# A change to a kernel

A Trainium2 kernel in raw Bass. Each change is traced through the code before it is run; then its result is given, and at the end why.

## The inputs

From the reference program:

~~~python
kernel_name = 'mk_decoder_postln_d1_seqx_r4_37e981'
~~~

The reference program's inputs, by name, type and shape:

~~~text
x: float32 [16, 128, 256]
ctx_512: float32 [16, 128, 128]
itok_BxS2xS_0_7: int32 [16, 128, 128]
L0_attn_W_q: float32 [512, 256]
L0_attn_W_k: float32 [512, 256]
L0_attn_W_v: float32 [256, 256]
L0_attn_W_alpha_w: float32 [512, 256]
L0_attn_W_alpha_b: float32 [512]
L0_attn_W_o: float32 [256, 256]
L0_xattn_proj_in: float32 [8, 512, 256]
L0_xattn_proj_out: float32 [8, 256, 512]
L0_ffn_w1_w: float32 [1024, 256]
L0_ffn_w1_s: float32 [1024]
L0_ffn_w2_w: float32 [1024, 256]
L0_ffn_w2_s: float32 [1024]
L0_ffn_h1_w: float32 [1024, 1024]
L0_ffn_h1_s: float32 [1024]
L0_ffn_h2_w: float32 [1024, 1024]
L0_ffn_h2_s: float32 [1024]
L0_ffn_w3_w: float32 [256, 1024]
L0_ffn_w3_s: float32 [256]
~~~

## The kernel

This version passes the check below. Parts that the changes do not touch are left out, as marked.

~~~python
import math
from contextlib import ExitStack
import numpy as np
import concourse.bass as bass
from concourse import mybir
F32 = mybir.dt.float32
F32R = mybir.dt.float32r
I32 = mybir.dt.int32
ALU = mybir.AluOpType
ACT = mybir.ActivationFunctionType
AX_X = mybir.AxisListType.X
RMAX = bass.bass_isa.ReduceOp.max
P = 128
B, S, D = 16, 128, 256
H, DH = 8, 64
HD = H * DH
E, DX = 8, 512
F = 1024
DC, XC, FC = D // P, DX // P, F // P
J = 4
G = B // J
N = J * S
# ... lines 23 to 30 left out
PIECES = WF // PIECE
assert S == P and B * H == P and WF % PIECE == 0 and PIECES == 2 * (2 * 8 + 6)
def decoder_kernel(nc, x, xT, wproj, wo, alpha_b, ctx, itok, wx, wffn, ffn_s, w3_s, out):
    with ExitStack() as stack:
# ... lines 35 to 45 left out
        def sem(name):
            return stack.enter_context(nc.semaphore(name))
# ... lines 48 to 54 left out
        gates, ident, scales, neq = small("gates", [B, E]), small("ident", [P]), small("scales", [4, FC]), small("neq", [PIECES])
        expert_no = small("expert_no", [E])
        bn, mv, var_eps = small("bn", [J, 6]), small("mv", [J, 2]), small("var_eps", [J])
# ... lines 58 to 84 left out
        bT, aT, mT, decT, betT, eT, rT, BT, AT, B_tok, val = (
# ... lines 86 to 92 left out
        decay = at("decay", o_w + 71680, [J, H * S])
# ... lines 94 to 96 left out
        xn = at("xn", o_w + 24576, [J, D])
# ... lines 98 to 106 left out
        xf_hi, xf_wide = both("xf_hi", o_xh, [DC, N])
        xf_lo = at_r("xf_lo", o_xh + 4096, [DC, N])
# ... lines 109 to 118 left out
        bank = [stack.enter_context(nc.psum_tensor(f"bank{i}", [P, 512], F32)) for i in range(8)]
# ... lines 120 to 142 left out
        s_al_out = sem("al_out")
        s_v_out = sem("v_out")
# ... lines 145 to 157 left out
        s_A_ok = sem("A_ok")
        s_B_T = sem("B_T")
        s_BtokOK = sem("BtokOK")
# ... lines 161 to 164 left out
        s_flag_ok = sem("flag_ok")
        s_attn_ready = sem("attn_ready")
        s_fall_v = sem("fall_v")
        s_fall_vin = sem("fall_vin")
        s_fall_step = sem("fall_step")
        s_fall_chain = sem("fall_chain")
        s_fall_r = sem("fall_r")
        s_fall_rin = sem("fall_rin")
# ... lines 173 to 178 stand in the diff
        s_Mlo_ok = sem("Mlo_ok")
        s_vlo_ok = sem("vlo_ok")
        s_y_mm = sem("y_mm")
# ... lines 182 to 184 left out
        s_res_ok = sem("res_ok")
        s_bn_tick = sem("bn_tick")
        s_bn_ok = sem("bn_ok")
        s_mv_ok = sem("mv_ok")
        s_ve_ok = sem("ve_ok")
        s_rstd_ok = sem("rstd_ok")
        s_xn_ok = sem("xn_ok")
# ... lines 192 to 199 left out
        s_gated_ok = sem("gated_ok")
# ... lines 201 to 211 left out
        s_f_rstd = sem("f_rstd")
        s_f_xn = sem("f_xn")
        s_f_keep = sem("f_keep")
# ... lines 215 to 220 stand in the diff
        s_f_hf = sem("f_hf")
        s_f_hi = sem("f_hi")
        s_f_lo = sem("f_lo")
        s_e_y = sem("e_y")
        s_e_mul = sem("e_mul")
# ... lines 226 to 232 left out
        abc_in = [sem(f"abc_in{j}") for j in range(J)]
# ... lines 234 to 237 left out
        def groups(eng, body, *more):
            with eng.Fori(0, G - 1) as g:
                body(g, False, *more)
            body(G - 1, True, *more)
        def steps(eng, step, *more):
            step(-1, False, True, True, *more)
            with eng.Fori(0, G - 2) as g:
                step(g, True, True, True, *more)
            step(G - 2, True, True, False, *more)
            step(G - 1, True, False, False, *more)
        def pairs_of_experts(eng, body):
# ... lines 249 to 254 stand in the diff
            sp_.dma_start(v_dram.rearrange("b t d -> t b d"), v_sb[:, :, :]).then_inc(s_fall_v, 16)
            sp_.wait_ge(s_fall_v, 16)
            with sp_.Fori(0, S) as t:
                sp_.wait_ge(s_fall_step, t + 1)
                sp_.dma_start(v_now[:, :], v_dram[:, bass.ds(t, 1), :].rearrange("b o d -> b (o d)").unsqueeze(1).to_broadcast([B, H, D])
# ... lines 260 to 263 left out
            with sp_.Fori(0, B) as b:
                sp_.wait_ge(s_fall_sum, b + 1)
                sp_.dma_start(r_heads[:, :, :], r_dram[bass.ds(b * H, H)].rearrange("h t d -> t h d")).then_inc(s_fall_rin, 16)
            sp_.wait_ge(s_fall_sum, B + 1)
# ... lines 268 to 273 stand in the diff
            dve.memset(r_now[:, :], 0.0)
            with dve.Fori(0, S) as t:
                a_t, b_t = AT[:, bass.ds(t, 1)], BT[:, bass.ds(t, 1)]
                dve.wait_ge(s_fall_vin, t * 16 + 16)
                dve.tensor_scalar(n_now[:, :], v_now[:, :], b_t, None, ALU.mult).then_inc(s_fall_step, 1)
                dve.wait_ge(s_fall_step, t + 2)
                dve.scalar_tensor_tensor(out=raw_now[:, :], in0=r_now[:, :], scalar=a_t, in1=n_now[:, :],
                                         op0=ALU.mult, op1=ALU.add)
                dve.scalar_tensor_tensor(out=mx_now[:, :], in0=r_now[:, :], scalar=a_t, in1=n_now[:, :],
                                         op0=ALU.mult, op1=ALU.max)
                dve.scalar_tensor_tensor(out=sg_now[:, :], in0=r_now[:, :], scalar=a_t, in1=n_now[:, :],
                                         op0=ALU.mult, op1=ALU.min).then_inc(s_fall_chain, 1)
                dve.wait_ge(s_fall_chain, t * 4 + 1)
                dve.scalar_tensor_tensor(out=mx_now[:, :], in0=sg_now[:, :], scalar=-1.0, in1=mx_now[:, :],
                                         op0=ALU.mult, op1=ALU.max).then_inc(s_fall_chain, 1)
                dve.wait_ge(s_fall_chain, t * 4 + 2)
                dve.tensor_scalar(sg_now[:, :], raw_now[:, :], 0.0, 2.0, ALU.is_ge, ALU.mult).then_inc(s_fall_chain, 1)
                dve.wait_ge(s_fall_chain, t * 4 + 3)
                dve.scalar_tensor_tensor(out=sg_now[:, :], in0=sg_now[:, :], scalar=1.0, in1=mx_now[:, :],
                                         op0=ALU.subtract, op1=ALU.mult).then_inc(s_fall_chain, 1)
                dve.wait_ge(s_fall_chain, t * 4 + 4)
                dve.wait_ge(s_fall_rin, t * 16 + 16)
                dve.scalar_tensor_tensor(out=r_now[:, :], in0=sg_now[:, :], scalar=EPS, in1=raw_now[:, :],
                                         op0=ALU.mult, op1=ALU.add).then_inc(s_fall_r, 1)
# ... lines 298 to 307 stand in the diff
                c0, n = COLS[name]
                sp_.dma_start(wp_raw[:, :, c0:c0 + n], wproj[:, :, c0:c0 + n]).then_inc(wp_in[i], 16)
                if i == 0:
                    sp_.dma_start(x0T[:, 0:J], xT[:, 0:J]).then_inc(s_x0T_in, 16)
                if i == 2:
                    sp_.dma_start(bias_b[:, :], alpha_b.partition_broadcast(P)).then_inc(s_bias_in, 16)
            for g in range(G):
                a, b = slice(J * g, J * g + J), slice(J * g + J, J * g + 2 * J)
# ... lines 316 to 319 left out
                if g < G - 1:
# ... lines 321 to 328 left out
            sp_.wait_ge(s_A_ok, 1)
            sp_.dma_start(a_dram, AT[:, :]).then_inc(s_A_out, 16)
            sp_.wait_ge(s_flag_ok, 1)
# ... lines 332 to 336 left out
                sp_.nop()
            def decays(g):
                for j in range(J):
# ... lines 340 to 346 stand in the diff
                sp_.dma_start(wx_raw[:, e, IN], wx[bass.ds(expert, 1), :, IN].rearrange("e p w -> p (e w)")).then_inc(wx_in[e][0], 16)
                sp_.wait_ge(s_down_mm, (units + 2) * J)
                sp_.dma_start(wx_raw[:, e, OUT], wx[bass.ds(expert, 1), :, OUT].rearrange("e p w -> p (e w)")).then_inc(wx_in[e][1], 16)
            load_expert(0, 2, 7)
            sp_.wait_ge(s_M_ok, B + J)
            sp_.dma_start(ctx_sb[:, :, :], ctx).then_inc(s_gate_again, 16)
            sp_.dma_start(itok_sb[:, :, :], itok).then_inc(s_gate_again, 16)
            def pair(p, last):
                for u in range(8):
                    if not last or u < 6:
# ... lines 357 to 365 left out
            sp_.wait_ge(s_up_mm, E * G * XC)
            sp_.dma_start(s3_b[:, :], w3_s.partition_broadcast(P)).then_inc(s_s3_in, 16)
# ... lines 368 to 380 left out
        def _(pool):
# ... lines 382 to 395 left out
            def project(g, last):
                for j in range(J):
# ... lines 398 to 400 left out
                    pool.tensor_tensor(qk[:, j % 2], q_sb[:, j % 2], k_sb[:, j % 2], ALU.mult).then_inc(s_qk_ok, 1)
# ... lines 402 to 405 left out
            def expert_low(e, n):
                for c in range(4):
                    pool.wait_ge(s_wxhi_ok, n * 4 + c + 1)
                    a = slice(c * WX // 4, (c + 1) * WX // 4)
                    pool.tensor_tensor(wx_lo[:, e, a], wx_raw[:, e, a], wx_hi[:, e, a].bitcast(F32), ALU.subtract).then_inc(s_wxlo_ok, 1)
            expert_low(0, 0)
            def start(g, j):
                pool.wait_ge(s_M_ok, g * J + j + 1)
                pool.tensor_tensor(decay[:, j].rearrange("p (h s) -> p h s", h=H), ident[:, :].unsqueeze(1).to_broadcast([P, H, S]),
                                   B_tok[:, bass.ds((g * J + j) * H, H)].unsqueeze(2).to_broadcast([P, H, S]),
                                   ALU.mult).then_inc(s_start_ok, 1)
            def halves_v(g):
                for j in range(J):
                    pool.wait_ge(s_vhi_ok, g * J + j + 1)
                    pool.tensor_tensor(vs_lo[:, j], v_sb[:, bass.ds(g * J + j, 1)].rearrange("p o d -> p (o d)"), vs_hi[:, j].bitcast(F32),
                                       ALU.subtract).then_inc(s_vlo_ok, 1)
            def halves_M(g):
                for j in range(J):
                    pool.wait_ge(s_Mhi_ok, g * J + j + 1)
                    pool.tensor_tensor(M_lo[:, j], M_f[:, j], M_hi[:, j].bitcast(F32), ALU.subtract).then_inc(s_Mlo_ok, 1)
            def root(g):
                pool.wait_ge(s_ve_ok, g + 1)
                pool.tensor_tensor(rstd[:, :], var_eps[:, :], neghalf[:, :], ALU.pow).then_inc(s_rstd_ok, 1)
            def step(g, units, back, front):
# ... lines 430 to 447 stand in the diff
            expert_low(0, 2)
            def pair(p, last):
                expert_low(1, p * 2 + 1)
                if not last:
# ... lines 452 to 458 left out
            pool.partition_all_reduce(wide_all[:, :], wide_col[:, :], P, RMAX).then_inc(s_wide_a, 1)
            pool.wait_ge(s_wide_f, 1)
            wide = pool.value_load(wide_flag[0:1, 0:1], min_val=0, max_val=1)
            def ffn(g, last, exact):
                if exact:
                    for n in range(3 * FC):
                        pool.wait_ge(s_f_hi, g * 3 * FC + n + 1)
                        dst, hi = [(ha_lo, ha_hi), (hb_lo, hb_hi), (ha_lo, ha_hi)][n // FC]
                        pool.tensor_tensor(dst[:, n % FC], hf[:, n % 3], hi[:, n % FC].bitcast(F32), ALU.subtract).then_inc(s_f_lo, 1)
# ... lines 468 to 479 left out
        def _(act):
# ... lines 481 to 494 left out
            def project(g, last):
                for j in range(J):
# ... lines 497 to 499 left out
                    act.activation(q_sb[:, r], bank[r * 3][:, :], ACT.Copy).then_inc(s_q_out, 1)
                    act.wait_ge(s_k_mm, t + 1)
                    act.activation(k_sb[:, r], bank[r * 3 + 1][:, :], ACT.Copy).then_inc(s_k_out, 1)
                    act.wait_ge(s_al_out, t + 3)
# ... lines 504 to 509 left out
                    if not last:
# ... lines 511 to 513 left out
                    act.wait_ge(s_v_out, t + 3)
# ... lines 515 to 518 left out
            def expert_high(e, n):
                for c in range(4):
                    if c % 2 == 0:
                        act.wait_ge(wx_in[e][c // 2], n // 2 * 16 + 16 if isinstance(n, int) else (n - e) * 8 + 16)
                    a = slice(c * WX // 4, (c + 1) * WX // 4)
                    act.activation(wx_hi[:, e, a], wx_raw[:, e, a], ACT.Copy).then_inc(s_wxhi_ok, 1)
            expert_high(0, 0)
            act.wait_ge(s_wo_in, 16)
            act.activation(wo_hi[:, :, :], wo_raw[:, :, :], ACT.Copy).then_inc(s_wo_hi_ok, 1)
            act.wait_ge(s_tab_d, 2)
            act.activation(decT[:, :], decT[:, :], ACT.Exp).then_inc(s_tab_exp, 1)
            act.activation(betT[:, :], betT[:, :], ACT.Exp).then_inc(s_tab_exp, 1)
            act.wait_ge(s_attn_ready, 1)
            def halves_v(g):
                for j in range(J):
                    act.wait_ge(s_y_mm, g * J + j + 1)
                    act.activation(vs_hi[:, j], v_sb[:, bass.ds(g * J + j, 1)].rearrange("p o d -> p (o d)"), ACT.Copy).then_inc(s_vhi_ok, 1)
            def half_M(g, j):
                act.wait_ge(s_M_ok, g * J + j + 1 + J)
                act.activation(M_hi[:, j], M_f[:, j], ACT.Copy).then_inc(s_Mhi_ok, 1)
            def halves_y(g):
                for j in range(J):
                    act.wait_ge(s_y_mm, g * J + j + 1 + J)
                    act.wait_ge(s_o_mm, g * J + j + 1)
                    act.activation(yT_hi[:, j], bank[4 + j][:, 0:D].rearrange("p (c s) -> p c s", c=DC), ACT.Copy).then_inc(s_yhi_ok, 1)
            def keep_x(g):
                for j in range(J):
                    act.wait_ge(s_xn_ok, g * J + j + 1)
                    act.activation(x_tok[:, bass.ds(g * J + j, 1)].rearrange("p o d -> p (o d)"), xn[:, j], ACT.Copy).then_inc(s_xkeep_ok, 1)
            def halves_x(g):
                for j in range(J):
                    act.wait_ge(s_xT_mm, g * J + j + 1)
                    act.activation(xT_hi[:, :, bass.ds((g * J + j) * S, S)], bank[4 + j][:, 0:D].rearrange("p (c s) -> p c s", c=DC),
                                   ACT.Copy).then_inc(s_xThi_ok, 1)
            def relu(unit, place, c):
                act.wait_ge(s_up_mm, unit * XC + c + 1)
                act.wait_ge(s_down_mm, (unit + 1) * J)
                act.activation(hx_hi[:, place, c], bank[c % 2][:, :], ACT.Relu).then_inc(s_relu_ok, 1)
            def step(g, units, back, front):
                for c in range(XC):
                    if units:
                        relu(g * 2, 0, c)
                    if c == 1 and back:
# ... lines 562 to 573 stand in the diff
                if back:
                    halves_x(g + 1)
                if front:
                    for j in range(2 if units else 0, J):
                        half_M(g + 2, j)
            halves_v(0)
            for j in range(J):
                half_M(0, j)
            steps(act, step)
            expert_high(0, 2)
            def keep(n0):
# ... lines 585 to 590 stand in the diff
                        relu(p * 8 + u, u % 2, c)
                    if u == 1:
                        expert_high(1, p * 2 + 1)
                    if u == 5 and not last:
# ... lines 595 to 609 stand in the diff
                    act.wait_ge(s_f_mm, (g * 3 * FC + n) + 1)
                    if layer == 0:
                        act.wait_ge(s_f_hf, g * FC + m + 3)
                        act.activation(silu[:, m % 2], bank[2 * (m % 4)][:, :], ACT.Silu, scale=scales[:, 0, m:m + 1]).then_inc(s_f_silu, 1)
                    else:
                        b = bank[m % 4]
                        if exact:
                            act.wait_ge(s_f_lo, g * 3 * FC + n + 1)
                            act.activation(hf[:, n % 3], b[:, :], ACT.Gelu, scale=scales[:, 1 + layer, m:m + 1]).then_inc(s_l_out, 1)
                        else:
                            dst = [hb_wide, ha_wide][layer - 1]
                            act.activation(dst[:, m], b[:, :], ACT.Gelu, scale=scales[:, 1 + layer, m:m + 1]).then_inc(s_l_out, 1)
                    if n == 2 * FC - 1 and not last:
# ... lines 623 to 633 stand in the diff
        def _(pe):
            def product(dst, pairs, inc=None):
                for n, (a, b) in enumerate(pairs):
                    mm = pe.matmul(dst, a, b, start=(n == 0), stop=(n == len(pairs) - 1))
                if inc is not None:
                    mm.then_inc(inc, 1)
                return mm
            def three(a_hi, a_lo, b_hi, b_lo):
                return [(a_hi, b_hi), (a_hi, b_lo), (a_lo, b_hi)]
            def project(g, last):
                for j in range(J):
                    t, r = g * J + j, j % 2
                    pe.wait_ge(s_xs_lo_ok, t + 1)
                    for n, name in enumerate("qkav"):
                        c0, cn = COLS[name]
                        pe.wait_ge(s_wp_lo_ok, n + 1)
                        pe.wait_ge((s_q_out, s_k_out, s_al_out, s_v_out)[n], t + 1)
                        dst = bank[6 + r][:, 0:D] if name == "v" else bank[r * 3 + n][:, :]
                        product(dst, [pair for c in range(DC) for pair in three(
# ... lines 653 to 656 left out
            pe.wait_ge(s_sp_ok, B + 2)
            pe.wait_ge(s_b_red, B + 2)
            pe.wait_ge(s_q_out, B + 2)
            pe.wait_ge(s_k_out, B + 2)
            pe.transpose(bank[0][:, 0:P], b_tok[:, :, :].rearrange("p b h -> p (b h)"), ident[:, :]).then_inc(s_ba_T, 1)
            pe.transpose(bank[1][:, 0:P], a_tok[:, :, :].rearrange("p b h -> p (b h)"), ident[:, :]).then_inc(s_ba_T, 1)
            pe.wait_ge(s_chain, 8)
            pe.transpose(bank[2][:, 0:P], BT[:, :], ident[:, :]).then_inc(s_B_T, 1)
            pe.wait_ge(s_extremes_ok, 1)
# ... lines 666 to 671 stand in the diff
                for j in range(J):
                    t = g * J + j
                    pe.wait_ge(s_Mlo_ok, t + 1)
                    pe.wait_ge(s_vlo_ok, t + 1)
                    pe.wait_ge(s_xTlo_ok, t + 1)
                    for c in range(DC):
                        a = slice(c * P, c * P + P)
                        mm = product(bank[4 + j][:, a], three(vs_hi[:, j, a], vs_lo[:, j, a], M_hi[:, j], M_lo[:, j]))
                    mm.then_inc(s_y_mm, 1)
            def projected(g):
                for j in range(J):
                    t = g * J + j
                    pe.wait_ge(s_ylo_ok, t + 1)
                    pe.wait_ge(s_res_ok, t + 1)
                    product(bank[4 + j][:, D:2 * D], [pair for c in range(DC) for pair in three(
                        yT_hi[:, j, c], yT_lo[:, j, c], wo_hi[:, c], wo_lo[:, c])], s_o_mm)
            def turned(g):
                for j in range(J):
                    pe.wait_ge(s_xn_ok, g * J + j + 1)
                    pe.transpose(bank[4 + j][:, 0:P], xn[:, j, 0:P], ident[:, :])
                    pe.transpose(bank[4 + j][:, P:2 * P], xn[:, j, P:2 * P], ident[:, :]).then_inc(s_xT_mm, 1)
            def up(unit, e, g, c, expert):
# ... lines 694 to 699 left out
                a, cols = slice(c * P, c * P + P), bass.ds(g * N, N)
                product(bank[c % 2][:, :], [pair for i in range(DC) for pair in three(
                    wi_hi[:, i, a], wi_lo[:, i, a], xT_hi[:, i, cols], xT_lo[:, i, cols])], s_up_mm)
            def down(unit, place, e, j, expert):
# ... lines 704 to 709 left out
                for c in range(XC):
                    if j == 0:
                        pe.wait_ge(s_hlo_ok, unit * XC + c + 1 + 2)
                    for i, (x_, w_) in enumerate(three(hx_hi[:, place, c, a], hx_lo[:, place, c, a], wo_h[:, c], wo_l[:, c])):
                        mm = pe.matmul(bank[2 + j % 2][:, 0:D], x_, w_, start=(c == 0 and i == 0), stop=(c == XC - 1 and i == 2))
                mm.then_inc(s_down_mm, 1)
            def step(g, units, back, front):
# ... lines 717 to 727 left out
                if back:
                    turned(g + 1)
                if units:
                    for j in range(J):
                        down(g * 2 + 1, 1, 1, j, 1)
            pe.sem_inc(s_y_mm, J)
            pe.sem_inc(s_o_mm, J)
            pe.sem_inc(s_down_mm, 2 * J)
            steps(pe, step)
            def norm2_T(n0):
                for j in range(J):
                    pe.wait_ge(s_f_xn, n0 + j + 1)
                    pe.transpose(bank[4 + j][:, 0:P], xn2[:, j, 0:P], ident[:, :])
                    pe.transpose(bank[4 + j][:, P:2 * P], xn2[:, j, P:2 * P], ident[:, :]).then_inc(s_f_T, 1)
            def pair(p, last):
# ... lines 743 to 751 stand in the diff
            pairs_of_experts(pe, pair)
            pe.wait_ge(s_wide_f, 1)
            wide = pe.value_load(wide_flag[0:1, 0:1], min_val=0, max_val=1)
            W1, W2, H1, H2, W3 = 0, DC * F, 2 * DC * F, 2 * DC * F + FC * F, 2 * DC * F + 2 * FC * F
            def ffn(g, last, exact):
                wf = wf_hi if exact else wf_raw
                x_parts = [xf_hi, xf_lo] if exact else [xf_wide]
                a_parts = [ha_hi, ha_lo] if exact else [ha_wide]
                b_parts = [hb_hi, hb_lo] if exact else [hb_wide]
                pe.wait_ge(s_f_xlo if exact else s_f_xhi, g * J + J)
                for m in range(FC):
                    r = 2 * (m % 4)
                    if m == 2:
                        pe.wait_ge(s_e_mul, g * J + 1)
                    for o, b in ((W1, r), (W2, r + 1)):
                        pe.wait_ge(s_f_hf, g * FC + m + 1)
                        mm = product(bank[b][:, :], [(wf[:, o + c * F + m * P:o + c * F + m * P + P], part[:, c])
                                                     for c in range(DC) for part in x_parts])
                    mm.then_inc(s_f_mm, 1)
                for layer, (o, parts) in enumerate(((H1, a_parts), (H2, b_parts))):
                    for m in range(FC):
                        n = (layer + 1) * FC + m
                        if m < 4:
                            pe.wait_ge(s_f_hf, g * FC + FC - 2 + 4) if layer == 0 else pe.wait_ge(s_l_out, (g * 2 + layer) * FC - 4 + m + 1)
                        else:
                            pe.wait_ge(s_l_out, (g * 2 + layer) * FC + m - 4 + 1)
                        for k in range(FC):
                            if m == 0:
                                if exact:
                                    pe.wait_ge(s_f_lo, g * 3 * FC + layer * FC + k + 4)
                                elif layer == 0:
                                    pe.wait_ge(s_f_hf, g * FC + k + 1 + 4)
                                else:
                                    pe.wait_ge(s_l_out, g * 2 * FC + k + 1)
                            for i, part in enumerate(parts):
                                mm = pe.matmul(bank[m % 4][:, :], wf[:, o + k * F + m * P:o + k * F + m * P + P], part[:, k],
                                               start=(k == 0 and i == 0), stop=(k == FC - 1 and i == len(parts) - 1))
                        mm.then_inc(s_f_mm, 1)
                    if layer == 0 and not last:
                        norm2_T((g + 1) * J)
                if not last:
                    pe.wait_ge(s_f_xlo if exact else s_f_xhi, (g + 2) * J)
                for pair in ((0, 1), (2, 3)):
                    for k in range(FC):
                        if pair[0] == 0:
                            pe.wait_ge(s_f_lo, g * 3 * FC + 2 * FC + k + 4) if exact else pe.wait_ge(s_l_out, g * 2 * FC + FC + k + 1)
                        for j in pair:
                            a = slice(j * S, j * S + S)
                            for i, part in enumerate(a_parts):
                                mm = pe.matmul(bank[4 + j][:, 0:D], part[:, k, a], wf[:, W3 + k * D:W3 + k * D + D],
                                               start=(k == 0 and i == 0), stop=(k == FC - 1 and i == len(a_parts) - 1))
                            if k == FC - 1:
# ... lines 804 to 809 stand in the diff
                groups(pe, ffn, True)
                pe.nop()
        @block.vector
        def _(dve):
            dve.sem_inc(s_al_out, 2)
            dve.sem_inc(s_v_out, 2)
            dve.sem_inc(s_b_red, 2)
# ... lines 817 to 822 stand in the diff
                dve.tensor_tensor(wp_lo[:, :, c0:c0 + cn], wp_raw[:, :, c0:c0 + cn], wp_hi[:, :, c0:c0 + cn].bitcast(F32),
                                  ALU.subtract).then_inc(s_wp_lo_ok, 1)
            dve.wait_ge(s_bias_in, 16)
            dve.wait_ge(s_const_ok, 2)
            def gate(b, e, scratch):
                dve.scalar_tensor_tensor(
                    out=scratch, in0=itok_sb[:, bass.ds(b, 1)].rearrange("p b k -> p (b k)"), scalar=expert_no[:, bass.ds(e, 1)],
                    in1=ctx_sb[:, bass.ds(b, 1)].rearrange("p b k -> p (b k)"), op0=ALU.is_equal, op1=ALU.mult,
                    accum_out=gates[:, bass.ds(b, 1), bass.ds(e, 1)].rearrange("p b e -> p (b e)"))
            def project(g, last):
                for j in range(J):
# ... lines 834 to 836 left out
                    dve.tensor_tensor(al[:, r], bank[r * 3 + 2][:, :], bias_b[:, :], ALU.add).then_inc(s_al_out, 1)
                    dve.wait_ge(s_v_mm, t + 1)
                    dve.tensor_scalar(sgn[:, :], bank[6 + r][:, 0:D], 0.0, 2 * EPS, ALU.is_ge, ALU.mult).then_inc(s_sgn_ok, 1)
                    dve.wait_ge(s_sgn_ok, t + 1)
                    dve.scalar_tensor_tensor(out=v_sb[:, bass.ds(t, 1)].rearrange("p o d -> p (o d)"), in0=sgn[:, :], scalar=EPS,
                                             in1=bank[6 + r][:, 0:D], op0=ALU.subtract, op1=ALU.add).then_inc(s_v_out, 1)
                    dve.wait_ge(s_qk_ok, t + 3)
                    dve.tensor_reduce(b_tok[:, bass.ds(t, 1)].rearrange("p o h -> p (o h)"), qk[:, r].rearrange("p (h d) -> p h d", h=H),
                                      AX_X, ALU.add).then_inc(s_b_red, 1)
# ... lines 846 to 848 left out
                    dve.scalar_tensor_tensor(out=sp[:, r], in0=al[:, r], scalar=0.0, in1=sp[:, r], op0=ALU.max,
                                             op1=ALU.add).then_inc(s_sp_sum, 1)
# ... lines 851 to 872 left out
            dve.tensor_tensor(wo_lo[:, :, :], wo_raw[:, :, :], wo_hi[:, :, :].bitcast(F32), ALU.subtract).then_inc(s_wo_lo_ok, 1)
# ... lines 874 to 880 left out
            dve.tensor_tensor(AT[:, :], AT[:, :], rT[:, :], ALU.mult).then_inc(s_A_ok, 1)
            dve.tensor_reduce(extremes[:, 2:3], BT[:, :], AX_X, ALU.min)
            dve.wait_ge(s_A_ok, 1)
            dve.tensor_reduce(extremes[:, 0:1], AT[:, :], AX_X, ALU.max).then_inc(s_extremes_ok, 1)
            dve.wait_ge(s_B_T, 1)
            dve.tensor_copy(B_tok[:, :], bank[2][:, 0:S]).then_inc(s_BtokOK, 1)
            dve.wait_ge(s_extremes_T, 1)
            rows = bank[3][0:1, 0:3 * P].rearrange("o (i n) -> o i n", i=3)
            dve.tensor_reduce(extreme[0:1, 0:2], rows[:, 0:2], AX_X, ALU.max)
            link(dve.tensor_reduce(extreme[0:1, 2:3], rows[:, 2], AX_X, ALU.min))
            dve.tensor_scalar(products[0:1, 0:1], extreme[0:1, 0:1], extreme[0:1, 1:2], None, ALU.mult)
            link(dve.tensor_scalar(products[0:1, 1:2], extreme[0:1, 2:3], EPS / 2.02, None, ALU.mult))
            dve.tensor_tensor(flag[0:1, :], products[0:1, 0:1], products[0:1, 1:2], ALU.is_gt).then_inc(s_flag_ok, 1)
            dve.wait_ge(s_flag_ok, 1)
            dve.wait_ge(s_BtokOK, 1)
            stepwise = dve.value_load(flag[0:1, 0:1], min_val=0, max_val=1)
            with dve.If(stepwise > 0):
                step_path(dve)
                dve.nop()
            with dve.Else():
# ... lines 901 to 910 stand in the diff
                for j in range(J):
                    if have is not None:
# ... lines 913 to 918 stand in the diff
                    dve.bn_aggr(mv[:, j], bn[:, j]).then_inc(means, 1)
                dve.wait_ge(means, n0 + J)
                dve.tensor_scalar(var_eps[:, :], mv[:, :, 1], LN_EPS, None, ALU.add).then_inc(var, 1)
            def norm_apply(row, dst, g, root, normed):
                dve.wait_ge(root, g + 1)
# ... lines 924 to 930 stand in the diff
                dve.wait_ge(s_scan_ok, g * J + j + 1 + J)
                dve.tensor_reduce(M_f[:, j], decay[:, j].rearrange("p (h s) -> p s h", h=H), AX_X, ALU.add).then_inc(s_M_ok, 1)
            def halves_y(g):
                for j in range(J):
                    dve.wait_ge(s_yhi_ok, g * J + j + 1)
                    dve.tensor_tensor(yT_lo[:, j], bank[4 + j][:, 0:D].rearrange("p (c s) -> p c s", c=DC), yT_hi[:, j].bitcast(F32),
                                      ALU.subtract).then_inc(s_ylo_ok, 1)
            def group_row(g, j):
                return x_tok[:, bass.ds(g * J + j, 1)].rearrange("p o d -> p (o d)")
            def residual(g):
# ... lines 941 to 947 stand in the diff
                    cols = bass.ds((g * J + j) * S, S)
                    dve.tensor_tensor(xT_lo[:, :, cols], bank[4 + j][:, 0:D].rearrange("p (c s) -> p c s", c=DC),
                                      xT_hi[:, :, cols].bitcast(F32), ALU.subtract).then_inc(s_xTlo_ok, 1)
            def low(unit, place, c):
                dve.wait_ge(s_relu_ok, unit * XC + c + 1)
                dve.scalar_tensor_tensor(out=hx_lo[:, place, c], in0=bank[c % 2][:, :], scalar=0.0, in1=hx_hi[:, place, c].bitcast(F32),
                                         op0=ALU.max, op1=ALU.subtract).then_inc(s_hlo_ok, 1)
            def gated(unit, g, j, expert):
                dve.wait_ge(s_down_mm, unit * J + j + 1 + 2 * J)
                dve.wait_ge(s_gated_ok, unit * J + j + 1)
                gate = gates[:, bass.ds(g * J + j, 1), bass.ds(expert, 1)].rearrange("p b e -> p (b e)")
                dve.scalar_tensor_tensor(out=group_row(g, j), in0=bank[2 + j % 2][:, 0:D], scalar=gate, in1=group_row(g, j),
                                         op0=ALU.mult, op1=ALU.add).then_inc(s_gated_ok, 1)
            def step(g, units, back, front):
                for c in range(XC):
                    if units:
                        low(g * 2, 0, c)
                    if c == 1 and back:
                        halves_y(g + 1)
                    if c in (0, 2) and front:
                        scan(g + 2, c // 2)
                if back:
                    residual(g + 1)
                if front:
# ... lines 972 to 998 stand in the diff
            steps(dve, step)
            def take_piece(p, u, i):
                n = ((p - 1) * 8 + u) * 2 + i
# ... lines 1002 to 1004 left out
                dve.scalar_tensor_tensor(out=stage[:, i], in0=stage[:, i], scalar=1.0, in1=wf_hi[:, bass.ds(n * PIECE, PIECE)].bitcast(F32),
                                         op0=ALU.mult, op1=ALU.not_equal, accum_out=neq[:, bass.ds(n, 1)]).then_inc(s_stage_used, 1)
            def norm2_stats(n0):
# ... lines 1008 to 1013 stand in the diff
                for u in range(8):
# ... lines 1015 to 1020 stand in the diff
                        if not last:
                            gate(u * 2 + c // 2, p * 2 + 2 + c % 2, masked_late[:, c])
                    if u == 5 and last:
                        dve.wait_ge(s_stage_used, PIECES + 2)
                        dve.tensor_reduce(wide_col[:, :], neq[:, :], AX_X, ALU.max).then_inc(s_wide_c, 1)
                        norm2_stats(0)
                    if u == 6 and last:
                        norm2_apply(0, 0)
                        dve.wait_ge(s_wide_a, 1)
# ... lines 1030 to 1045 stand in the diff
            dve.wait_ge(s_small_in, 16)
            def ffn(g, last, exact):
                for n in range(3 * FC):
                    layer, m = divmod(n, FC)
                    dst = [ha_hi, hb_hi, ha_hi][layer]
                    if layer == 0:
                        dve.wait_ge(s_f_silu, g * FC + m + 1)
                        if exact:
                            dve.wait_ge(s_f_lo, g * 3 * FC + n + 1)
# ... lines 1055 to 1057 left out
                        dve.scalar_tensor_tensor(out=o, in0=bank[2 * (m % 4) + 1][:, :], scalar=scales[:, 1, m:m + 1], in1=silu[:, m % 2],
                                                 op0=ALU.mult, op1=ALU.mult).then_inc(s_f_hf, 1)
                        if exact:
                            dve.wait_ge(s_f_hf, g * FC + m + 1 + 4)
                    elif exact:
                        dve.wait_ge(s_l_out, g * 2 * FC + (layer - 1) * FC + m + 1)
                    if exact:
                        dve.tensor_copy(dst[:, m], hf[:, n % 3]).then_inc(s_f_hi, 1)
# ... lines 1066 to 1068 left out
                    if n == 2 * FC + 1 and not last and exact:
                        norm2_low((g + 1) * J)
                for j in range(J):
                    t = g * J + j
                    dve.wait_ge(s_e_y, t + 1)
                    dve.tensor_tensor(y_s[:, j % 2], bank[4 + j][:, 0:D], s3_b[:, :], ALU.mult).then_inc(s_e_mul, 1)
                    dve.wait_ge(s_e_mul, t + 2)
                    row = x_tok[:, bass.ds(t, 1)].rearrange("p o d -> p (o d)")
                    dve.tensor_tensor(row, y_s[:, j % 2], row, ALU.add).then_inc(s_e_add, 1)
                for j in range(J):
                    dve.wait_ge(out_done[j], 16 * g + 16)
                norm_stats(g * J, lambda j: group_row(g, j), s_e_add, 0, s_e_bn, s_e_mv, s_e_ve)
                norm_apply(lambda j: group_row(g, j), xo, g, s_e_rstd, s_e_xo)
            for j in range(J):
                dve.sem_inc(out_done[j], 16)
            with dve.If(wide > 0):
# ... lines 1085 to 1091 stand in the diff
    return np.ascontiguousarray(np.asarray(w).T.reshape(chunks, P, -1).transpose(1, 0, 2))
def laid_out(i):
    a = {k: np.asarray(v) for k, v in i.items()}
    words = lambda *ws: np.ascontiguousarray(np.concatenate([w.reshape(P, -1) for w in ws], axis=1))
    return {
        "x": np.ascontiguousarray(a["x"]),
        "xT": np.ascontiguousarray(a["x"].reshape(B, S, DC, P).transpose(3, 0, 2, 1)),
        "wproj": np.concatenate([tiled(a["L0_attn_" + n], DC) for n in ("W_q", "W_k", "W_alpha_w", "W_v")], axis=2),
        "wo": tiled(a["L0_attn_W_o"], DC),
# ... lines 1101 to 1103 left out
        "wx": np.stack([words(tiled(a["L0_xattn_proj_in"][e], DC), tiled(a["L0_xattn_proj_out"][e], XC)) for e in range(E)]),
        "wffn": words(tiled(a["L0_ffn_w1_w"], DC), tiled(a["L0_ffn_w2_w"], DC), tiled(a["L0_ffn_h1_w"], FC),
# ... lines 1106 to 1120 left out
~~~

## The check

Each version is built for the chip and then run in the instruction-level simulator with its race detector on. The run must end, and the outputs must be finite and agree with the reference within bounds. A version can fail by a data race, a semaphore race, a deadlock, NaN or inf, wrong values, a read of memory that it has not written, or a refusal by the build. The simulator fills memory that was never written with NaN and refuses most reads of bytes that still belong to an earlier tile.

## Change 1, to the kernel above

~~~diff
--- before.py
+++ after.py
@@ -173,6 +173,7 @@
         s_fall_sum = sem("fall_sum")
         s_scan_ok = sem("scan_ok")
         s_start_ok = sem("start_ok")
+        s_spread = sem("spread")
         s_M_ok = sem("M_ok")
         s_Mhi_ok = sem("Mhi_ok")
         s_vhi_ok = sem("vhi_ok")
@@ -215,6 +216,7 @@
         s_f_T = sem("f_T")
         s_f_xhi = sem("f_xhi")
         s_f_xlo = sem("f_xlo")
+        s_f_first = sem("f_first")
         s_f_mm = sem("f_mm")
         s_l_out = sem("l_out")
         s_f_silu = sem("f_silu")
@@ -249,6 +251,7 @@
             with eng.Fori(1, E // 2 - 1) as p:
                 body(p, False)
             body(E // 2 - 1, True)
+        SPREAD = [bank[4:6], bank[6:8], bank[0:2], bank[2:4]]
         IN, OUT = slice(0, DC * DX), slice(DC * DX, WX)
         COLS = {"q": (0, HD), "k": (HD, HD), "a": (2 * HD, HD), "v": (3 * HD, D)}
         def step_path_dma(sp_):
@@ -268,6 +271,8 @@
             sp_.dma_start(a_dram, AT[:, :]).then_inc(s_A_out, 16)
             sp_.wait_ge(s_A_out, 32)
         def step_path(dve):
+            dve.wait_ge(s_start_ok, J)
+            dve.wait_ge(s_spread, J)
             dve.sem_inc(s_fall_step, 1)
             dve.sem_inc(s_fall_rin, 16)
             dve.sem_inc(s_fall_sum, 1)
@@ -298,10 +303,15 @@
                 dve.wait_ge(s_fall_r, t + 1)
             dve.memset(AT[:, :], 0.0)
             dve.memset(B_tok[:, :], 1.0 / H)
+            for j in range(J):
+                for i in range(2):
+                    dve.memset(SPREAD[j][i][:, :], 0.0)
             with dve.Fori(0, B) as b:
                 dve.wait_ge(s_fall_rin, 16 * S + 16 + 16 + b * 16)
                 dve.tensor_reduce(v_sb[:, bass.ds(b, 1)].rearrange("p o d -> p (o d)"), r_heads[:, :, :].rearrange("p h d -> p d h"),
                                   AX_X, ALU.add).then_inc(s_fall_sum, 1)
+            for n in range(J * H):
+                dve.tensor_scalar(decay[:, n // H, n % H * S:n % H * S + S], ident[:, :], 1.0 / H, None, ALU.mult)
         @block.sync
         def _(sp_):
             for i, name in enumerate("qkav"):
@@ -340,7 +350,7 @@
                     sp_.wait_ge(s_scan_ok, g * J + j + 1)
                     sp_.dma_start(a_bc[:, j], a_dram[bass.ds((g * J + j) * H, H), :].rearrange("h s -> (h s)").partition_broadcast(P)
                                   ).then_inc(abc_in[j], 16)
-            with sp_.Fori(0, G) as g:
+            with sp_.Fori(1, G) as g:
                 decays(g)
             def load_expert(e, expert, units):
                 sp_.wait_ge(s_up_mm, units * XC)
@@ -430,18 +440,18 @@
                 if front:
                     for j in range(J):
                         start(g + 2, j)
-                        if j == 1 and not units:
-                            root(g + 1)
-                if back and (units or not front):
+                if back:
                     root(g + 1)
+                if front:
+                    halves_v(g + 2)
                 if not units:
                     expert_low(1, 1)
                 if front:
-                    halves_v(g + 2)
                     halves_M(g + 2)
-            pool.wait_ge(s_attn_ready, 1)
+            pool.wait_ge(s_BtokOK, 1)
             for j in range(J):
                 start(0, j)
+            pool.wait_ge(s_attn_ready, 1)
             halves_v(0)
             halves_M(0)
             steps(pool, step)
@@ -562,12 +572,10 @@
                         halves_y(g + 1)
                 if front:
                     halves_v(g + 2)
-                if not units:
-                    expert_high(1, 1)
                 for c in range(XC):
                     if units:
                         relu(g * 2 + 1, 1, c)
-                    if c == 0 and back:
+                    if c == 2 and back:
                         keep_x(g + 1)
                     if c > 1 and front and units:
                         half_M(g + 2, c - 2)
@@ -585,6 +593,12 @@
                 for j in range(J):
                     act.wait_ge(s_f_xn, n0 + j + 1)
                     act.activation(x_tok[:, bass.ds(n0 + j, 1)].rearrange("p o d -> p (o d)"), xn2[:, j], ACT.Copy).then_inc(s_f_keep, 1)
+            def norm2_T(n0, exact, done=s_f_xhi):
+                for j in range(J):
+                    act.wait_ge(s_f_T, n0 + j + 1)
+                    src = bank[4 + j][:, 0:D].rearrange("p (c s) -> p c s", c=DC)
+                    dst = (xf_hi if exact else xf_wide)[:, :, j * S:j * S + S]
+                    act.activation(dst, src, ACT.Copy).then_inc(done, 1)
             def pair(p, last):
                 for u in range(8):
                     for c in range(XC):
@@ -595,15 +609,10 @@
                         expert_high(0, p * 2 + 2)
                     if u == 7 and last:
                         keep(0)
+                        norm2_T(0, True)
             pairs_of_experts(act, pair)
             act.wait_ge(s_wide_f, 1)
             wide = act.value_load(wide_flag[0:1, 0:1], min_val=0, max_val=1)
-            def norm2_T(n0, exact):
-                for j in range(J):
-                    act.wait_ge(s_f_T, n0 + j + 1)
-                    src = bank[4 + j][:, 0:D].rearrange("p (c s) -> p c s", c=DC)
-                    dst = (xf_hi if exact else xf_wide)[:, :, j * S:j * S + S]
-                    act.activation(dst, src, ACT.Copy).then_inc(s_f_xhi, 1)
             def ffn(g, last, exact):
                 for n in range(3 * FC):
                     layer, m = divmod(n, FC)
@@ -623,11 +632,11 @@
                         keep((g + 1) * J)
                         norm2_T((g + 1) * J, exact)
             with act.If(wide > 0):
-                norm2_T(0, False)
+                act.wait_ge(s_f_xlo, J)
+                norm2_T(0, False, s_f_first)
                 groups(act, ffn, False)
                 act.nop()
             with act.Else():
-                norm2_T(0, True)
                 groups(act, ffn, True)
                 act.nop()
         @block.tensor
@@ -666,6 +675,17 @@
             for i in range(3):
                 mm = pe.transpose(bank[3][0:1, i * P:i * P + P], extremes[:, i:i + 1], ident[:, :])
             mm.then_inc(s_extremes_T, 1)
+            pe.wait_ge(s_A_ok, 1)
+            pe.wait_ge(s_v_out, B + 2)
+            pe.wait_ge(s_al_out, B + 2)
+            for j in range(J):
+                if j == J - 1:
+                    pe.wait_ge(s_flag_ok, 1)
+                for h in range(H):
+                    n = j * H + h
+                    mm = pe.matmul(SPREAD[j][h // 4][:, h % 4 * S:h % 4 * S + S], ident[:, n:n + 1].to_broadcast([P, P]), AT[:, :],
+                                   start=True, stop=True)
+                mm.then_inc(s_spread, 1)
             pe.wait_ge(s_attn_ready, 1)
             pe.wait_ge(s_wo_lo_ok, 1)
             def mixed(g):
@@ -743,9 +763,9 @@
                 for c in range(XC):
                     up(p * 8, 0, 0, c, p * 2)
                 for u in range(8):
-                    if u == 7 and last:
-                        norm2_T(0)
                     for c in range(XC):
+                        if u == 7 and last and c == 2:
+                            norm2_T(0)
                         if u < 7:
                             up(p * 8 + u + 1, (u + 1) // G, (u + 1) % G, c, p * 2 + (u + 1) // G)
                         down(p * 8 + u, u % 2, u // G, c, p * 2 + u // G)
@@ -804,6 +824,7 @@
                                 mm.then_inc(s_e_y, 1)
             with pe.If(wide > 0):
                 pe.wait_ge(s_raw_in, 16)
+                pe.wait_ge(s_f_first, J)
                 groups(pe, ffn, False)
                 pe.nop()
             with pe.Else():
@@ -817,6 +838,7 @@
             dve.sem_inc(s_qk_ok, 2)
             dve.sem_inc(s_sp_ok, 2)
             dve.sem_inc(s_scan_ok, J)
+            dve.sem_inc(s_M_ok, J)
             for n, name in enumerate("qkav"):
                 c0, cn = COLS[name]
                 dve.wait_ge(s_wp_hi_ok, n + 1)
@@ -901,10 +923,12 @@
                 dve.nop()
             dve.sem_inc(s_res_ok, J)
             dve.sem_inc(s_xTlo_ok, J)
-            dve.sem_inc(s_M_ok, J)
             dve.sem_inc(s_hlo_ok, 2)
             dve.sem_inc(s_gated_ok, 2)
             dve.sem_inc(s_stage_used, 2)
+            dve.sem_inc(s_f_hf, 4)
+            dve.sem_inc(s_f_lo, 3)
+            dve.sem_inc(s_e_mul, 1)
             dve.wait_ge(s_xtok_in, 16)
             dve.memset(products[:, :], 0.0).then_inc(s_attn_ready, 1)
             def norm_stats(n0, row, have, extra, stats, means, var):
@@ -913,6 +937,8 @@
                         dve.wait_ge(have, n0 + j + 1 + extra)
                         dve.sem_inc(s_bn_tick, 1)
                     dve.bn_stats(bn[:, j], row(j)).then_inc(stats, 1)
+                norm_means(n0, stats, means, var)
+            def norm_means(n0, stats, means, var):
                 for j in range(J):
                     dve.wait_ge(stats, n0 + j + 1)
                     dve.sem_inc(s_bn_tick, 1)
@@ -924,7 +950,7 @@
                 for j in range(J):
                     dve.tensor_scalar(dst[:, j], row(j), mv[:, j, 0:1], rstd[:, j:j + 1], ALU.subtract, ALU.mult).then_inc(normed, 1)
             def scan(g, j):
-                dve.wait_ge(abc_in[j], 16 * g + 16)
+                dve.wait_ge(abc_in[j], 16 * g)
                 dve.wait_ge(s_start_ok, g * J + j + 1)
                 dve.tensor_tensor_scan(decay[:, j], a_bc[:, j], decay[:, j], 0.0, ALU.mult, ALU.add).then_inc(s_scan_ok, 1)
             def sum_heads(g, j):
@@ -941,7 +967,10 @@
                 for j in range(J):
                     dve.wait_ge(s_o_mm, g * J + j + 1 + J)
                     dve.tensor_tensor(group_row(g, j), bank[4 + j][:, D:2 * D], group_row(g, j), ALU.add).then_inc(s_res_ok, 1)
-                norm_stats(g * J, lambda j: group_row(g, j), s_res_ok, J, s_bn_ok, s_mv_ok, s_ve_ok)
+                    dve.wait_ge(s_res_ok, g * J + j + 1 + J)
+                    dve.sem_inc(s_bn_tick, 1)
+                    dve.bn_stats(bn[:, j], group_row(g, j)).then_inc(s_bn_ok, 1)
+                norm_means(g * J, s_bn_ok, s_mv_ok, s_ve_ok)
             def halves_x(g):
                 for j in range(J):
                     dve.wait_ge(s_xThi_ok, g * J + j + 1)
@@ -972,27 +1001,32 @@
                     scan(g + 2, 2)
                 if units:
                     low(g * 2 + 1, 1, 0)
-                if back:
-                    norm_apply(lambda j: group_row(g + 1, j), xn, g + 1, s_rstd_ok, s_xn_ok)
                 for c in range(XC):
                     if units:
                         if c < XC - 1:
                             low(g * 2 + 1, 1, c + 1)
                         gated(g * 2, g, c, 0)
+                    if c == 0 and back:
+                        norm_apply(lambda j: group_row(g + 1, j), xn, g + 1, s_rstd_ok, s_xn_ok)
                     if front:
                         if c == 0:
                             scan(g + 2, 3)
                         elif c < 3 and units:
                             sum_heads(g + 2, c - 1)
-                if back:
-                    halves_x(g + 1)
                 for j in range(J):
                     if units:
                         gated(g * 2 + 1, g, j, 1)
+                    if j == 0 and back:
+                        halves_x(g + 1)
                     if front and (j < 2 or not units):
                         sum_heads(g + 2, j + (2 if units else 0))
             for j in range(J):
-                scan(0, j)
+                dve.wait_ge(s_spread, j + 1)
+                dve.wait_ge(s_start_ok, j + 1)
+                for i in range(2):
+                    half = slice(i * H // 2 * S, (i + 1) * H // 2 * S)
+                    scanned = dve.tensor_tensor_scan(decay[:, j, half], SPREAD[j][i][:, :], decay[:, j, half], 0.0, ALU.mult, ALU.add)
+                scanned.then_inc(s_scan_ok, 1)
                 if j > 0:
                     sum_heads(0, j - 1)
             sum_heads(0, J - 1)
@@ -1008,6 +1042,12 @@
                 norm_stats(n0, lambda j: x_tok[:, bass.ds(n0 + j, 1)].rearrange("p o d -> p (o d)"), None, 0, s_f_bn, s_f_mv, s_f_ve)
             def norm2_apply(n0, g):
                 norm_apply(lambda j: x_tok[:, bass.ds(n0 + j, 1)].rearrange("p o d -> p (o d)"), xn2, g, s_f_rstd, s_f_xn)
+            def norm2_low(n0):
+                for j in range(J):
+                    dve.wait_ge(s_f_xhi, n0 + j + 1)
+                    src = bank[4 + j][:, 0:D].rearrange("p (c s) -> p c s", c=DC)
+                    cols = slice(j * S, j * S + S)
+                    dve.tensor_tensor(xf_lo[:, :, cols], src, xf_hi[:, :, cols].bitcast(F32), ALU.subtract).then_inc(s_f_xlo, 1)
             def pair(p, last):
                 for c in range(XC):
                     low(p * 8, 0, c)
@@ -1015,6 +1055,8 @@
                     for c in range(XC):
                         if u < 7:
                             low(p * 8 + u + 1, (u + 1) % 2, c)
+                        if u == 7 and c == 3 and last:
+                            norm2_low(0)
                         gated(p * 8 + u, u % G, c, p * 2 + u // G)
                         if c < 2 and (not last or u < 6):
                             take_piece(p, u, c)
@@ -1030,16 +1072,7 @@
                         dve.tensor_scalar(wide_flag[:, :], wide_all[:, :], 0.0, None, ALU.is_gt).then_inc(s_wide_f, 1)
             dve.wait_ge(s_gate_again, 32)
             pairs_of_experts(dve, pair)
-            def norm2_low(n0):
-                for j in range(J):
-                    dve.wait_ge(s_f_xhi, n0 + j + 1)
-                    src = bank[4 + j][:, 0:D].rearrange("p (c s) -> p c s", c=DC)
-                    cols = slice(j * S, j * S + S)
-                    dve.tensor_tensor(xf_lo[:, :, cols], src, xf_hi[:, :, cols].bitcast(F32), ALU.subtract).then_inc(s_f_xlo, 1)
             dve.wait_ge(s_gated_ok, B * E + 2)
-            dve.sem_inc(s_f_hf, 4)
-            dve.sem_inc(s_f_lo, 3)
-            dve.sem_inc(s_e_mul, 1)
             dve.wait_ge(s_wide_f, 1)
             wide = dve.value_load(wide_flag[0:1, 0:1], min_val=0, max_val=1)
             dve.wait_ge(s_s3_in, 16)
@@ -1085,7 +1118,6 @@
                 groups(dve, ffn, False)
                 dve.nop()
             with dve.Else():
-                norm2_low(0)
                 groups(dve, ffn, True)
                 dve.nop()
 def tiled(w, chunks):
~~~

### Trace

1. The diff, hunk by hunk.
- New semaphores `s_spread` and `s_f_first`.
- New `SPREAD`: bank pairs 4-5, 6-7, 0-1, 2-3.
- `step_path` waits for `s_start_ok` and `s_spread` at J, and later clears the `SPREAD` banks and writes `decay`.
- SP `decays` runs over g = 1..3.
- Pool `step`: `root`, `halves_v`, `expert_low(1, 1)` and `halves_M` are reordered, and `start(0, j)` moves ahead of `s_attn_ready`.
- ACT `step`: `expert_high(1, 1)` is removed, and `keep_x` moves to c == 2.
- ACT `norm2_T` moves up, with its exact form in the last pair. The wide branch signals `s_f_first`.
- PE: 32 broadcast matmuls into `SPREAD`, `norm2_T(0)` at c == 2, and a wait on `s_f_first`.
- DVE: seeds move earlier, `norm_means` is split out, `scan` waits 16*g, `step` is reordered, group 0 scans read PSUM, and `norm2_low` moves.

2. Broadcast matmuls. The stationary operand `ident[:, n:n + 1].to_broadcast([P, P])` has value 1 only at partition n. The output is therefore `AT[n, s]` on all partitions. At j=0, h=0 it goes to bank 4 columns 0-127. At j=1, h=5, n=13 it goes to bank 7 columns 128-255. At j=3, h=7, n=31 it goes to bank 3 columns 384-511. Each output fits one bank, and every product in a bank is complete in one matmul, so clearing of accumulation bits loses nothing.

3. Are those banks free? Bank 4 held k of odd tokens (waited `s_k_out` B+2), bank 5 held alpha (`s_al_out` B+2), and banks 6 and 7 held v (`s_v_out` B+2). Banks 0 and 1 are written after `s_A_ok`; their readers stand in left-out lines, and `AT` is the end of that chain. Bank 2 is read by the `B_tok` copy and bank 3 by the `rows` reductions. Both come before the flag instruction on VectorE, which the Trainium skill describes as strict FIFO, and PE waits for `s_flag_ok` before j == 3. No reader is found unprotected.

4. When are the `SPREAD` banks reused? `mixed(0)` at j writes bank 4+j after `s_Mlo_ok` j+1, which follows `half_M(0, j)`, `sum_heads(0, j)` and scan j. Bank 5 (j=1) was read by scan 0, and bank 7 (j=3) by scan 1, so both are clear by then. The first expert products need turned x of group 0, and so come after all four scans.

5. Decay counts. `scan(1, 0)` waits `abc_in[0] >= 16`, the first DMA at g=1. That DMA waits `s_scan_ok >= 5`, which is seed 4 plus `scan` of (0,0). At g=3, j=3 the DMA waits 16 and the scan waits 48 after three DMAs. The counts agree.

6. Early `start(0, j)`. It waits `s_M_ok >= j + 1`, and the seed J is now issued at the head of VectorE. `B_tok` is covered by `s_BtokOK`. In the stepwise branch, VectorE waits for all four starts and spreads before rewriting `B_tok`, `AT` and the banks. Zero coefficients with `decay` = ident/8 then scan to ident/8, and eight heads sum to the identity. This is consistent; the byte overlap of `decay` with older buffers rests on left-out lines.

7. The removed `expert_high(1, 1)`. Which line now writes `wx_hi[:, 1]` for expert 1 and raises `s_wxhi_ok` from 4 to 8? ACT's printed text runs without a gap from `def expert_high` to `expert_high(0, 2)`. Its calls are `expert_high(0, 0)` before attention, `expert_high(0, 2)` after `steps(act, step)`, and those in `pair`. The changed `step` has none, and no added line elsewhere calls it.

8. Who waits for it? Pool keeps `if not units: expert_low(1, 1)`, executed in `step(-1, False, True, True)`. Its loop begins with `pool.wait_ge(s_wxhi_ok, n * 4 + c + 1)`, and with n=1, c=0 that is 5. After `expert_high(0, 0)` the count is 4: the passing code's waits of 1..4 for n=0 and 5..8 for n=1 match the calls one for one. The next possible increment is the first of `expert_high(0, 2)`, after all of ACT's steps.

9. Can ACT reach `expert_high(0, 2)` while Pool stands at that wait? Pool in `step(-1)` has issued `start(1, j)`, `root(0)` and `halves_v(1)`; `halves_M(1)` comes after the stalled `expert_low(1, 1)`. So `s_Mlo_ok` stays at 4, from `halves_M(0)`. ACT finishes `step(-1)`, where `half_M(1, j)` needs only `s_M_ok`, and enters `step(0)`. There c == 1 calls `halves_y(1)`, with `act.wait_ge(s_y_mm, g * J + j + 1 + J)`, which is 9 for group 1, j=0.

10. Where does 9 come from? PE seeds `s_y_mm` by 4 and `mixed(0)` brings it to 8. The ninth is `mixed(1)`, j=0, gated by `pe.wait_ge(s_Mlo_ok, t + 1)` with t=4, so 5. That fifth increment belongs to Pool's `halves_M(1)`. The cycle is closed: Pool waits for ACT's `s_wxhi_ok`, ACT waits for PE's `s_y_mm`, and PE waits for Pool's `s_Mlo_ok`.

11. Could the stepwise branch escape it? Both VectorE branches join before `s_attn_ready`, and the ACT, Pool and PE steps are the same afterwards. The cycle does not depend on data or timing.

12. The remaining places, briefly. `norm_apply` at c == 0 waits for `root`, and Pool issues `root(g + 1)` before any expert work. ACT `keep_x` at c == 2 only delays a copy. ACT's wide-branch `norm2_T` waits `s_f_xlo >= J` before rereading banks 4-7 and signals `s_f_first`, for which PE waits. The early seeds `s_f_hf`, `s_f_lo` and `s_e_mul` are constants added before any FFN use. All of these lie at or beyond the stall, or are harmless.

13. Weighing. Unseen overlays and bank 0-1 readers leave small possibilities of a race. The missing high half of expert 1 halts three engines on every schedule, in the first steps, before any output is stored. The forecast is a deadlock, with Pool at `s_wxhi_ok >= 5`.

Verdict before the run: it deadlocks (chance of passing: 3 in 100).

### Result

The version deadlocked.

~~~text
DeadlockException: Deadlock detected!
simulate(): machine quiescent with 14 timeline(s) still parked — deadlock:
  Core 0: PL waits for ACT, ACT waits for PE, PE waits for PL.
  The program has branches, so an instruction said to be still to come may never run.
  Core 0: PL is stuck at I-761 (TensorTensor, kernel.py:420): wxhi_ok (Sem179) is 4 and must be >= 5. ACT I-1744 (Activation, kernel.py:534) would add 1, but comes 115 instructions after I-1483, where ACT is stuck; 15 more instructions would add to it.
  Core 0: ACT is stuck
~~~

## Trying a fix

Step 7 found this fault: the removed `expert_high(1, 1)` leaves `wxhi_ok` at 4, where Pool's I-761 needs 5; steps 8 to 10 close the printed cycle. ACT's own stuck line is cut. A repair restores the producer ahead of ACT's first dependence on `halves_M(1)`.

~~~diff
--- before.py
+++ after.py
@@ -573,4 +573,6 @@
                 if front:
                     halves_v(g + 2)
+                if not units:
+                    expert_high(1, 1)
                 for c in range(XC):
                     if units:
~~~

In `step(-1)` ACT again raises `s_wxhi_ok` from 4 to 8, waiting only for the expert's load. Pool then passes `expert_low(1, 1)` and reaches `halves_M(1)`, so `mixed(1)` can run. The call stands where the passing kernel had it, and the moved `keep_x` stays at c == 2. What remains is a race or a value fault that the stall hid, in the early starts, the `SPREAD` banks or `norm2_low`; the printed counts there agree. Chance of passing: 84 in 100.

The patched version failed with a data race.

~~~text
PsumBankConflict: PSUM bank conflict (core 0): PE WRITE(bank3) and the earlier DVE READ(bank3) both use PSUM bank 3, partitions 0-31, and nothing orders them: the earlier instruction is DVE instruction #753 and engine PE is only synchronized with DVE instructions through #752. Two engines may not access one 2048-byte PSUM bank within the same 32-partition quadrant at the same time, reads included and whether or not their bytes overlap (here partitions 0-127 on DVE and 0-127 on PE): the bank is one single-ported RAM per partition and the hardware does not arbitrate. On trn2 the NEFF runs to completion and NRT reports TRAINIUM_NC_ERROR_TYPE_PSUM_COLLISION (NRT_EXEC_COMPLETED_WITH_ERR, code 1004), a colliding read can return corrupted data and a colliding Activation or DVE write is mostly dropped; measured for every pairing of a PE write, an Activation read or write and a DVE read or write in one block, clean across quadrants and across banks. Order the two with a semaphore wait, or put them on different banks. (neuron-cc's scheduler fences such pairs, in a pass concourse does not run; 
~~~

### A second try, on top of the first

The deadlock is gone and a second fault that it hid shows. The message, cut at its end, names an unordered PE write and DVE read #753 of bank 3. #753 is likely the last `gated`: at u == 7, c == 3 it reads bank 3 right after `norm2_low(0)`, whose `s_f_xlo` count starts the FFN on PE. At m == 1, `(W2, r + 1)` writes bank 3, and its `s_f_hf` wait for 2 is met by the seed of 4. That seed formerly followed `dve.wait_ge(s_gated_ok, B * E + 2)`; the change moved it ahead of `s_attn_ready`, and `norm2_low` ahead of the last `gated`. PE needs its own wait for all 130 counts of `s_gated_ok`. At m == 1 it covers banks 2 and 3 in both branches and keeps both moves.

~~~diff
--- before.py
+++ after.py
@@ -784,4 +784,6 @@
                 for m in range(FC):
                     r = 2 * (m % 4)
+                    if m == 1:
+                        pe.wait_ge(s_gated_ok, B * E + 2)
                     if m == 2:
                         pe.wait_ge(s_e_mul, g * J + 1)
~~~

The seed gives 2 and the `gated` calls give B * E = 128, so the wait for 130 names the last of them and puts its bank 3 read before the write. PE has issued every `down` by then, so no cycle forms, and later groups pass at once. Banks 0 and 1 are read last by `low` and `relu`, ahead of `norm2_low`; banks 4 to 7 are covered by `s_f_xlo` or `s_f_first`. Overlays set in left-out lines stay the main risk. Chance of passing: 85 in 100.

The patched version passed the check.

The run confirms both hunks together, though not on a chip; the first had already cleared the deadlock alone. The patch cures both faults and gives up only the overlap of PE's m == 1 products with the last `gated`. The first forecast's "the printed counts there agree" was not enough: with the seed moved ahead of `s_attn_ready`, the `s_f_hf` wait for 2 no longer kept PE behind the last `gated`. That #753 is the last `gated` stays a reading, which the pass supports. For the check's run, no other place needs mending.

## Why change 1 failed

Two rules decide the case. From the code and the first message: a wait needs an increment that does not itself depend, through other engines, on that wait having passed. Before the change, the call in ACT's `step` protected Pool. A chip would hang too, since the Trainium skill's page on debugging hangs lists unsatisfiable semaphore waits as a cause.

From the second message: two engines may not use one PSUM bank and quadrant unordered, reads included. The late seed of `s_f_hf` had kept PE behind the last `gated`. In the exact branch so had `norm2_low(0)`, which then stood after it.

The trace in hindsight. The forecast before the run was right. Steps 7, 8 and 10 decided it: the missing call, the count of 4 against 5, and the cycle that the message names.

Step 12 is false where it counts the early seeds among what is harmless. After the first try the simulator reported a conflict on bank 3, and the wait for `s_gated_ok` in the patched version removed it.

Steps 9 and 10 place ACT at `s_y_mm` 9. Lines 717 to 727, the first part of PE's `step`, are left out, so ACT may stand at `relu` instead; the result settles only the cycle. Step 3 also rested on left-out lines.

To carry over. When a change removes or moves a producer call or a seed increment, recount each wait on that semaphore against the increments still queued ahead, and list which earlier bank reads the old position of the call or seed had kept ordered.
